# PSUM bank layout redivided between accumulators and transposes, with the matmul unit order rearranged

A Trainium2 kernel in raw Bass, reviewed for correctness before it was run.

## The reference

~~~python
import numpy as np
import jax
import jax.numpy as jnp
def _softmax(x, axis=-1):
    return jax.nn.softmax(x, axis=axis)
def _gelu(x):
    return jax.nn.gelu(x, approximate=True)
def _silu(x):
    return jax.nn.silu(x)
def _sigmoid(x):
    return jax.nn.sigmoid(x)
def _layernorm(x, axis=-1, eps=1e-05):
    m = jnp.mean(x, axis=axis, keepdims=True)
    v = jnp.var(x, axis=axis, keepdims=True)
    return (x - m) / jnp.sqrt(v + eps)
def _scatter_add(tgt, idx, src, axis=0):
    return tgt.at[idx].add(src)
def _segment_sum(src, seg, n):
    return jax.ops.segment_sum(src, seg, n)
kernel_name = 'mk_conv_preact_d1_conv_nchw2048_r2_a66e94'
def setup_inputs(seed: int=0):
    np.random.seed(seed)
    _w = jnp.asarray
    def _rec_inputs():
        import jax
        import jax.numpy as jnp
        _gk = jax.random.key(seed)
        x = -9.26e-05 + 0.9999 * jax.random.normal(jax.random.fold_in(_gk, 1), (4, 1024, 48, 48), jnp.float32)
        return x
    x = _rec_inputs()
    def _L0_conv_setup():
        import jax, jax.numpy as jnp
        import numpy as np
        N, C, H, WD = (4, 1024, 48, 48)
        KH = 9
        key = jax.random.key(seed)
        k1, k2, k3 = jax.random.split(key, 3)
        fea = jax.random.normal(k1, (N, C, H, WD), dtype=jnp.float32)
        W = jax.random.normal(k2, (C, C, KH, 1), dtype=jnp.float32) * 0.01
        b = jax.random.normal(k3, (C,), dtype=jnp.float32) * 0.01
        return {'fea': fea, 'W': W, 'b': b}
    _L0_conv_all = _L0_conv_setup()
    _L0_conv_in = {k: v for k, v in _L0_conv_all.items() if k in ('W', 'b')}
    del _L0_conv_all
    return {'x': x, 'L0_conv_W': _L0_conv_in['W'], 'L0_conv_b': _L0_conv_in['b']}
def reference(x, L0_conv_W, L0_conv_b):
    import jax
    import jax.numpy as jnp
    def _L0_conv_ref(fea, W, b):
        import jax, jax.numpy as jnp
        import numpy as np
        N, C, H, WD = (4, 1024, 48, 48)
        KH = 9
        kh = W.shape[2]
        Wm = W[:, :, (kh - 1) // 2, 0]
        bb = b[None, :, None]
        def step(carry, x):
            new = jax.nn.relu(jnp.einsum('oc,ncw->now', Wm, carry) + bb) + x
            return (new, new)
        xs = jnp.moveaxis(fea, 2, 0)
        _, ys = jax.lax.scan(step, xs[0], xs[1:])
        down = jnp.concatenate([xs[:1], ys], axis=0)
        _, ys2 = jax.lax.scan(step, down[-1], down[:-1], reverse=True)
        stack = jnp.concatenate([ys2, down[-1:]], axis=0)
        return jnp.moveaxis(stack, 0, 2)
    def _gn(v, G=32, eps=1e-05):
        B_, C_, H_, W_ = v.shape
        g = v.reshape(B_, G, C_ // G, H_, W_)
        m = jnp.mean(g, axis=(2, 3, 4), keepdims=True)
        s = jnp.var(g, axis=(2, 3, 4), keepdims=True)
        return ((g - m) / jnp.sqrt(s + eps)).reshape(v.shape)
    def _ln_c(v, eps=1e-06):
        m = jnp.mean(v, axis=1, keepdims=True)
        s = jnp.var(v, axis=1, keepdims=True)
        return (v - m) / jnp.sqrt(s + eps)
    def _ln_t(v, eps=1e-05):
        m = jnp.mean(v, axis=-1, keepdims=True)
        s = jnp.var(v, axis=-1, keepdims=True)
        return (v - m) / jnp.sqrt(s + eps)
    def _to_tokens(v):
        B_, C_, H_, W_ = v.shape
        return v.reshape(B_, C_, H_ * W_).transpose(0, 2, 1)
    def _from_tokens(t, like):
        B_, C_, H_, W_ = like.shape
        return t.transpose(0, 2, 1).reshape(B_, C_, H_, W_)
    x = x + _L0_conv_ref(_gn(x), L0_conv_W, L0_conv_b)
    return x
_drawn_inputs = setup_inputs
def setup_inputs(seed=0):
    import zlib
    import numpy as np
    out = dict(_drawn_inputs(seed))
    spreads = {}
    factors = {'L0_conv_b': 8.0}
    for name, (base, spread) in spreads.items():
        noise = np.random.default_rng([zlib.crc32(name.encode()), seed]).standard_normal(out[name].shape)
        drawn = base * np.exp(spread * noise) if base else spread * noise
        out[name] = jnp.asarray(drawn.astype(out[name].dtype))
    for name, factor in factors.items():
        out[name] = (out[name] * factor).astype(out[name].dtype)
    return out
~~~

## The kernel before

This version failed with a data race:

~~~text
PsumBankConflict: PSUM bank conflict (core 0): PE WRITE(bank4) and the earlier Activation READ(bank4) both use PSUM bank 4, partitions 0-31, and nothing orders them: the earlier instruction is Activation instruction #12 and engine PE is only synchronized with Activation instructions through #5. Two engines may not access one 2048-byte PSUM bank within the same 32-partition quadrant at the same time, reads included and whether or not their bytes overlap (here partitions 0-127 on Activation and 0-127 on PE): the bank is one single-ported RAM per partition and the hardware does not arbitrate. On trn2 the NEFF runs to completion and NRT reports TRAINIUM_NC_ERROR_TYPE_PSUM_COLLISION (NRT_EXEC_COMPLETED_WITH_ERR, code 1004), a colliding read can return corrupted data and a colliding Activation or DVE write is mostly dropped; measured for every pairing of a PE write, an Activation read or write and a DVE read or write in one block, clean across quadrants and across banks. Order the two with a semaphore wait, or put them on different banks. (neuron-cc's scheduler fences such pairs, in a pass concourse does not run; Tile serializes the accesses to each PSUM bank.)
Prior Instruction I-1803 : ACT Activation wait:S[t_ready]>=1 out=[dt.float32r@st_hi_set:[[2048, 128], [256, 2], [1, 128]]] in=[dt.float32@bank4_set:[[512, 128], [1, 256]], 0, 1, 0] func=ActivationFunctionType.Copy  update:S[hi_ready]++1
[cut]
~~~

~~~python
from contextlib import ExitStack
import numpy as np
import concourse.bass as bass
from concourse import mybir
from concourse.alu_op_type import AluOpType as ALU
F32 = mybir.dt.float32
F32R = mybir.dt.float32r
ACT = mybir.ActivationFunctionType
P = 128
K = 8
C = 1024
H = 48
NI = 4
CHUNKS = 3
Q = 64
HALF = 512
PIECE = 256
PIECES = 4
GN_GROUP = 32
NG = C // GN_GROUP
GN_EPS = 1e-5
BN_DIM = 6
TILE_PAIRS = 12
TILES = 6
COL_CHUNKS = 4
LAST_CHUNKS = 8
A_SLOTS = 6
A_OWN = 4
Y_SLOTS = 4
X_SLOTS = 4
ROWS = H - 1
STEPS = CHUNKS * ROWS * 2
G = STEPS // 2
V_POOL = 5
MEMBERS = ((0, 1), (2, 0), (1, 2))
TAKEN = (0, 2, 1)
HOMES = ((3, 1), (2, 0), (1, 2))
SLOTS = 4
UNITS = ((0, 0), (0, 1), (1, 0), (1, 1), (2, 0), (3, 0), (4, 0), (5, 0), (6, 0), (7, 0),
         (2, 1), (3, 1), (4, 1), (5, 1), (6, 1), (7, 1))
TURN_AFTER = {2: (1, 2), 4: (1, 3), 12: (0, 0), 14: (0, 1)}
def steps_of(g):
    lower, upper = MEMBERS[g % 3]
    t = {(2 * g) % 3: 2 * g, (2 * g + 1) % 3: 2 * g + 1}
    return ((lower, t[lower] // 3), (upper, t[upper] // 3))
def is_up(step):
    return step >= ROWS
def row_of(step):
    return 2 * ROWS - 1 - step if is_up(step) else step + 1
def maker(chunk, row):
    if row == 0:
        return (0, chunk) if chunk < 2 else (1, 1)
    g = (3 * (row - 1) + chunk) // 2
    return g + 2, MEMBERS[g % 3].index(chunk)
def build(nc, x_seq, w_t, bias, down_seq, out_seq):
    with ExitStack() as ctx:
        def sb(name, shape, dt=F32):
            return ctx.enter_context(nc.sbuf_tensor(name, shape, dt))
        def sem(name):
            return ctx.enter_context(nc.semaphore(name))
        w_hi = sb("w_hi", [P, K, C], F32R)
        w_lo = sb("w_lo", [P, K, C], F32R)
        st_hi = sb("st_hi", [P, K, SLOTS, Q], F32R)
        st_lo = sb("st_lo", [P, K, SLOTS, Q], F32R)
        area = [sb(f"area{a}", [P, TILE_PAIRS * C]) for a in range(2)]
        a_ring = sb("a_ring", [P, A_OWN * C])
        bias_sb = sb("bias_sb", [P, C])
        bn = sb("bn", [P, NG, TILES * BN_DIM])
        ident = sb("ident", [P, P])
        group_avg = sb("group_avg", [P, P])
        ones = sb("ones", [P, P])
        block_a = sb("block_a", [P, Q])
        block_b = sb("block_b", [P, Q])
        moments = sb("moments", [P, NG, 2])
        delta = sb("delta", [P, NG])
        spread = sb("spread", [P, NG])
        gn_mean = sb("gn_mean", [P, NG])
        gn_var = sb("gn_var", [P, NG])
        gn_root = sb("gn_root", [P, NG])
        gn_std = sb("gn_std", [P, NG])
        gn_rstd = sb("gn_rstd", [P, NG])
        eps = sb("eps", [P, 1])
        table_probe = sb("table_probe", [P, 1])
        bank = [ctx.enter_context(nc.psum_tensor(f"bank{b}", [P, HALF], F32)) for b in range(8)]
        stat_tile = [a[:, :].rearrange("p (j e) -> p j e", j=TILE_PAIRS) for a in area]
        w_raw = [area[0][:, k * C:(k + 1) * C] for k in range(K)]
        def late(i):
            return area[1][:, i * C:(i + 1) * C]
        y_tile = [late(i) for i in range(Y_SLOTS)]
        x_tile = [late(Y_SLOTS + i) for i in range(X_SLOTS)]
        summed = late(Y_SLOTS + X_SLOTS)
        a_tile = [a_ring[:, i * C:(i + 1) * C] for i in range(A_OWN)]
        a_tile += [late(Y_SLOTS + X_SLOTS + 1 + i) for i in range(A_SLOTS - A_OWN)]
        first_x = late(Y_SLOTS + X_SLOTS + 1 + A_SLOTS - A_OWN)
        def acc(g, half):
            return bank[2 * (g % 2) + half]
        def turned(yt, m):
            return bank[4 + 2 * (yt % 2) + m // 4][:, (m % 4) * P:(m % 4 + 1) * P]
        def turned_piece(yt, j, lo, hi):
            b = bank[4 + 2 * (yt % 2) + j // 2]
            v = b[:, (j % 2) * PIECE:(j % 2 + 1) * PIECE].rearrange("p (m s c) -> p m s c", m=2, s=2)
            return v[:, :, lo:hi, :]
        def cols(j):
            return slice(j * PIECE, (j + 1) * PIECE)
        def home(st, yt, j):
            if yt < 2:
                return st[:, 2 * j:2 * j + 2, (0, 2)[yt]:(2, 3)[yt], :]
            lower, upper = HOMES[(yt - 2) % 3]
            if lower < upper:
                return st[:, 2 * j:2 * j + 2, lower:upper + 1, :]
            return st[:, 2 * j:2 * j + 2, lower:(upper - 1 if upper else None):upper - lower, :]
        def halves(yt):
            return (1, 2) if yt == 1 else (0, 2)
        def stationary(st, g, k):
            first = TAKEN[g % 3]
            return st[:, k, first:first + 2, :].rearrange("p s c -> p (s c)")
        def per_group(tile):
            return tile.rearrange("p (i e) -> p i e", e=GN_GROUP)
        def table(t):
            return t[:, :].unsqueeze(2).broadcast_to([P, NG, GN_GROUP])
        stat_loaded = [[sem(f"stat_loaded{a}_{c}") for c in range(COL_CHUNKS)] for a in range(2)]
        last_loaded = [sem(f"last_loaded{c}") for c in range(LAST_CHUNKS)]
        first_loaded = [sem(f"first_loaded{i}") for i in range(2)]
        bias_loaded = sem("bias_loaded")
        w_loaded = [sem(f"w_loaded{k}") for k in range(K)]
        a_loaded = [sem(f"a_loaded{i}") for i in range(A_SLOTS)]
        x_loaded = [sem(f"x_loaded{i}") for i in range(X_SLOTS)]
        d_stored = [sem(f"d_stored{i}") for i in range(Y_SLOTS)]
        out_stored = [sem(f"out_stored{i}") for i in range(X_SLOTS)]
        w_hi_ready = sem("w_hi_ready")
        w_lo_ready = sem("w_lo_ready")
        w_lo_rest_ready = sem("w_lo_rest_ready")
        stats_done = sem("stats_done")
        const_ready = sem("const_ready")
        mask_step = sem("mask_step")
        mask_ready = sem("mask_ready")
        bn_step = sem("bn_step")
        moments_ready = sem("moments_ready")
        mean_summed = sem("mean_summed")
        spread_ready = sem("spread_ready")
        var_summed = sem("var_summed")
        std_ready = sem("std_ready")
        gn_ready = sem("gn_ready")
        p1_centred = sem("p1_centred")
        p1_ready = sem("p1_ready")
        first_centred = sem("first_centred")
        centred = sem("centred")
        xn_ready = sem("xn_ready")
        acc_ready = sem("acc_ready")
        sum_ready = sem("sum_ready")
        y_ready = sem("y_ready")
        t_ready = sem("t_ready")
        hi_ready = sem("hi_ready")
        lo_ready = sem("lo_ready")
        out_ready = sem("out_ready")
        def y_count(g, j):
            return PIECES * (g + 1) + j + 1
        def t_count(yt, j):
            return PIECES * yt + j + 1
        downs = [[not is_up(s) for _, s in steps_of(g)] for g in range(G)]
        stored_rows = {0: (0, 1), 1: (1,)}
        for g in range(G):
            stored_rows[g + 2] = tuple(i for i in range(2) if downs[g][i] and row_of(steps_of(g)[i][1]) < H - 1)
        d_count, so_far = {}, [0] * Y_SLOTS
        for yt in range(G + 2):
            so_far[yt % Y_SLOTS] += 16 * len(stored_rows[yt])
            d_count[yt] = so_far[yt % Y_SLOTS]
        made_out = {}
        for g in range(G):
            made_out[g] = tuple(i for i in range(2) if not downs[g][i] or row_of(steps_of(g)[i][1]) == H - 1)
        outs = [g for g in range(G) if made_out[g]]
        norms = [g for g in range(G) if any(downs[g])]
        assert outs[0] == 69 and all(len(made_out[g]) == 2 for g in outs) and norms == list(range(71))
        def load_step(g):
            made = [maker(c, row_of(s))[0] - 2 for c, s in steps_of(g) if is_up(s)]
            return max([g - A_SLOTS] + [m + 1 for m in made])
        def seq(chunk, row):
            return CHUNKS * row + chunk
        def half(tile, i):
            return tile[i * Q:(i + 1) * Q, :]
        block = ctx.enter_context(nc.Block())
        @block.sync
        def _(sp):
            def load_addend(g):
                for i, (c, s) in enumerate(steps_of(g)):
                    if is_up(s):
                        yt = maker(c, row_of(s))[0]
                        sp.wait_ge(d_stored[yt % Y_SLOTS], d_count[yt])
                        rows = down_seq[seq(c, row_of(s)), :, :]
                    else:
                        rows = x_seq[seq(c, row_of(s)), :, :]
                    sp.dma_start(half(a_tile[g % A_SLOTS], i), rows).then_inc(a_loaded[g % A_SLOTS], 16)
            def stat_source(i, lo, hi):
                j0 = 2 * TILE_PAIRS * i
                return x_seq[j0:j0 + 2 * TILE_PAIRS, :, lo:hi].rearrange("(j t) q e -> (t q) j e", t=2)
            for i in range(TILES - 1):
                for c in range(COL_CHUNKS):
                    if i >= 2:
                        sp.wait_ge(stats_done, (i - 2) * COL_CHUNKS + c + 1)
                    lo, hi = c * C // COL_CHUNKS, (c + 1) * C // COL_CHUNKS
                    sp.dma_start(stat_tile[i % 2][:, :, lo:hi], stat_source(i, lo, hi)
                                 ).then_inc(stat_loaded[i % 2][c], 16)
            for g in range(A_OWN):
                load_addend(g)
            for c in range(LAST_CHUNKS):
                if c % 2 == 0:
                    sp.wait_ge(stats_done, (TILES - 3) * COL_CHUNKS + c // 2 + 1)
                lo, hi = c * C // LAST_CHUNKS, (c + 1) * C // LAST_CHUNKS
                sp.dma_start(stat_tile[1][:, :, lo:hi], stat_source(TILES - 1, lo, hi)).then_inc(last_loaded[c], 16)
            sp.wait_ge(stats_done, (TILES - 1) * COL_CHUNKS)
            for k in range(K):
                sp.dma_start(w_raw[k], w_t[k]).then_inc(w_loaded[k], 16)
            sp.wait_ge(stats_done, (TILES - 1) * COL_CHUNKS + LAST_CHUNKS)
            for i, (yt, c) in enumerate(((0, 0), (0, 1), (1, 0), (1, 2))):
                dst = y_tile[0] if yt == 0 else first_x
                sp.dma_start(half(dst, i % 2), x_seq[c, :, :]).then_inc(first_loaded[yt], 16)
            for g in range(A_OWN, A_SLOTS):
                load_addend(g)
            sp.wait_ge(y_ready, PIECES)
            for i, c in enumerate((0, 1)):
                sp.dma_start(down_seq[c, :, :], half(y_tile[0], i)).then_inc(d_stored[0], 16)
            sp.wait_ge(p1_ready, 1)
            sp.dma_start(down_seq[2, :, :], half(y_tile[1], 1)).then_inc(d_stored[1], 16)
            def store_out(g):
                sp.wait_ge(out_ready, outs.index(g) + 1)
                for i, (c, s) in enumerate(steps_of(g)):
                    sp.dma_start(out_seq[seq(c, row_of(s)), :, :], half(x_tile[g % X_SLOTS], i)
                                 ).then_inc(out_stored[g % X_SLOTS], 16)
            for g in range(G):
                sp.wait_ge(y_ready, y_count(g, PIECES - 1))
                for i in stored_rows[g + 2]:
                    c, s = steps_of(g)[i]
                    yt = g + 2
                    sp.dma_start(down_seq[seq(c, row_of(s)), :, :], half(y_tile[yt % Y_SLOTS], i)
                                 ).then_inc(d_stored[yt % Y_SLOTS], 16)
                for to in range(g, min(G, g + A_SLOTS + 1)):
                    if to >= A_SLOTS and load_step(to) == g:
                        load_addend(to)
                if g - 1 in outs:
                    store_out(g - 1)
                to = g + 2
                if to in outs:
                    before = outs.index(to) // X_SLOTS
                    if before:
                        sp.wait_ge(out_stored[to % X_SLOTS], 32 * before)
                    for i, (c, s) in enumerate(steps_of(to)):
                        sp.dma_start(half(x_tile[to % X_SLOTS], i), x_seq[seq(c, row_of(s)), :, :]
                                     ).then_inc(x_loaded[to % X_SLOTS], 16)
            store_out(G - 1)
            for i in range(X_SLOTS):
                sp.wait_ge(out_stored[i], 32 * len([g for g in outs if g % X_SLOTS == i]))
        @block.gpsimd
        def _(pool):
            pool.memset(ones[:, :], 1.0).then_inc(mask_step, 1)
            pool.memset(block_a[:, :], 1.0 / GN_GROUP).then_inc(mask_step, 1)
            pool.memset(block_b[:, :], 1.0 / GN_GROUP).then_inc(mask_step, 1)
            pool.wait_ge(mask_step, 3)
            pool.affine_select(out=ident[:, :], in_=ones[:, :], pattern=[[-1, P]], compare_op=ALU.is_equal,
                               fill=0.0, base=0, channel_multiplier=1).then_inc(mask_ready, 1)
            def of_images(tile, pattern, base, mult):
                v = tile[:, :].rearrange("p (n w) -> p n w", n=NI)
                return pool.affine_select(out=v, in_=v, pattern=pattern, compare_op=ALU.is_ge, fill=0.0,
                                          base=base, channel_multiplier=mult)
            w = Q // NI
            of_images(block_a, [[-w, NI], [0, w]], 0, 1).then_inc(mask_step, 1)
            of_images(block_b, [[-w, NI], [0, w]], -Q, 1).then_inc(mask_step, 1)
            pool.wait_ge(mask_step, 5)
            of_images(block_a, [[w, NI], [0, w]], w - 1, -1).then_inc(mask_step, 1)
            of_images(block_b, [[w, NI], [0, w]], Q + w - 1, -1).then_inc(mask_step, 1)
            pool.wait_ge(mask_step, 7)
            for i in range(2):
                pool.tensor_tensor(group_avg[:, i * Q:(i + 1) * Q], block_a[:, :], block_b[:, :],
                                   ALU.add).then_inc(mask_ready, 1)
            for k in range(V_POOL):
                pool.wait_ge(w_hi_ready, k + 1)
                pool.tensor_tensor(w_lo[:, k, :], w_raw[k], w_hi[:, k, :].bitcast(F32),
                                   ALU.subtract).then_inc(w_lo_ready, 1)
            pool.wait_ge(gn_ready, 1)
            def normalise(g):
                pool.wait_ge(a_loaded[g % A_SLOTS], 32 * (g // A_SLOTS + 1))
                parts = Q * sum(downs[g])
                assert downs[g][0]
                t = per_group(a_tile[g % A_SLOTS])[0:parts]
                pool.tensor_tensor(t, t, table(gn_mean)[0:parts], ALU.subtract).then_inc(centred, 1)
                pool.wait_ge(centred, g + 1)
                pool.tensor_tensor(t, t, table(gn_rstd)[0:parts], ALU.mult).then_inc(xn_ready, 1)
            def first_tile():
                pool.wait_ge(first_loaded[1], 32)
                pool.tensor_tensor(per_group(y_tile[1]), per_group(first_x), table(gn_mean),
                                   ALU.subtract).then_inc(p1_centred, 1)
                pool.wait_ge(p1_centred, 1)
                pool.tensor_tensor(per_group(y_tile[1]), per_group(y_tile[1]), table(gn_rstd),
                                   ALU.mult).then_inc(p1_ready, 1)
            def output(g):
                n = outs.index(g)
                pool.wait_ge(x_loaded[g % X_SLOTS], 32 * (n // X_SLOTS + 1))
                pool.wait_ge(y_ready, y_count(g, PIECES - 1))
                t = x_tile[g % X_SLOTS]
                pool.tensor_tensor(t, t, y_tile[(g + 2) % Y_SLOTS], ALU.add).then_inc(out_ready, 1)
            first_tile()
            for g in norms:
                normalise(g)
            for g in outs:
                output(g)
        @block.scalar
        def _(act):
            act.dma_start(bias_sb[:, :], bias[0:1, :].broadcast_to([P, C])).then_inc(bias_loaded, 16)
            act.wait_ge(const_ready, 1)
            act.activation(table_probe[:, :], eps[:, 0:1], ACT.Sqrt)
            for k in range(2):
                act.wait_ge(w_loaded[k], 16)
                act.activation(w_hi[:, k, :], w_raw[k], ACT.Copy).then_inc(w_hi_ready, 1)
            act.wait_ge(var_summed, 1)
            act.activation(gn_std[:, :], bank[7][:, 0:NG], ACT.Sqrt, bias=eps[:, 0:1]).then_inc(std_ready, 1)
            for k in range(2, K):
                act.wait_ge(w_loaded[k], 16)
                act.activation(w_hi[:, k, :], w_raw[k], ACT.Copy).then_inc(w_hi_ready, 1)
            def split_hi(yt, j):
                act.wait_ge(t_ready, t_count(yt, j))
                act.activation(home(st_hi, yt, j), turned_piece(yt, j, *halves(yt)), ACT.Copy).then_inc(hi_ready, 1)
            for yt in range(G + 1):
                for j in range(PIECES):
                    split_hi(yt, j)
        @block.vector
        def _(dve):
            dve.memset(eps[:, :], GN_EPS).then_inc(const_ready, 1)
            def group_stats(i, lo, hi):
                for n in range(lo, hi):
                    final = dve.bn_stats(bn[:, n, i * BN_DIM:(i + 1) * BN_DIM],
                                         stat_tile[i % 2][:, :, n * GN_GROUP:(n + 1) * GN_GROUP])
                return final
            for i in range(TILES - 1):
                for c in range(COL_CHUNKS):
                    dve.wait_ge(stat_loaded[i % 2][c], 16 * (i // 2 + 1))
                    group_stats(i, c * NG // COL_CHUNKS, (c + 1) * NG // COL_CHUNKS).then_inc(stats_done, 1)
            def group_moments(c):
                dve.wait_ge(stats_done, (TILES - 1) * COL_CHUNKS + c + 1)
                for n in range(c * NG // LAST_CHUNKS, (c + 1) * NG // LAST_CHUNKS):
                    final = dve.bn_aggr(moments[:, n, :], bn[:, n, :])
                final.then_inc(moments_ready, 1)
            for c in range(LAST_CHUNKS):
                dve.wait_ge(last_loaded[c], 16)
                group_stats(TILES - 1, c * NG // LAST_CHUNKS, (c + 1) * NG // LAST_CHUNKS).then_inc(stats_done, 1)
                if c >= 1:
                    group_moments(c - 1)
            group_moments(LAST_CHUNKS - 1)
            dve.wait_ge(mean_summed, 1)
            dve.wait_ge(moments_ready, LAST_CHUNKS)
            dve.tensor_tensor(delta[:, :], moments[:, :, 0], bank[6][:, 0:NG], ALU.subtract).then_inc(bn_step, 1)
            dve.wait_ge(bn_step, 1)
            dve.tensor_tensor(spread[:, :], delta[:, :], delta[:, :], ALU.mult).then_inc(bn_step, 1)
            dve.wait_ge(bn_step, 2)
            dve.tensor_tensor(spread[:, :], spread[:, :], moments[:, :, 1], ALU.add).then_inc(spread_ready, 1)
            dve.tensor_copy(gn_mean[:, :], bank[6][:, 0:NG]).then_inc(bn_step, 1)
            dve.wait_ge(var_summed, 1)
            dve.wait_ge(std_ready, 1)
            dve.reciprocal(gn_root[:, :], gn_std[:, :]).then_inc(bn_step, 1)
            dve.tensor_scalar(gn_var[:, :], bank[7][:, 0:NG], GN_EPS, None, ALU.add).then_inc(bn_step, 1)
            dve.wait_ge(bn_step, 4)
            dve.tensor_tensor(spread[:, :], gn_root[:, :], gn_root[:, :], ALU.mult).then_inc(bn_step, 1)
            dve.wait_ge(bn_step, 6)
            dve.scalar_tensor_tensor(out=delta[:, :], in0=spread[:, :], scalar=-0.5, in1=gn_var[:, :],
                                     op0=ALU.mult, op1=ALU.mult).then_inc(bn_step, 1)
            dve.wait_ge(bn_step, 7)
            dve.scalar_tensor_tensor(out=gn_rstd[:, :], in0=delta[:, :], scalar=1.5, in1=gn_root[:, :],
                                     op0=ALU.add, op1=ALU.mult).then_inc(gn_ready, 1)
            def split_lo(yt, j):
                dve.wait_ge(hi_ready, t_count(yt, j))
                dve.tensor_tensor(home(st_lo, yt, j), turned_piece(yt, j, *halves(yt)),
                                  home(st_hi, yt, j).bitcast(F32), ALU.subtract).then_inc(lo_ready, 1)
            dve.wait_ge(gn_ready, 1)
            dve.wait_ge(first_loaded[0], 32)
            per = PIECE // GN_GROUP
            for j in range(PIECES):
                t = per_group(y_tile[0])[:, j * per:(j + 1) * per]
                dve.tensor_tensor(t, t, table(gn_mean)[:, j * per:(j + 1) * per], ALU.subtract
                                  ).then_inc(first_centred, 1)
                dve.wait_ge(first_centred, j + 1)
                dve.tensor_tensor(t, t, table(gn_rstd)[:, j * per:(j + 1) * per], ALU.mult).then_inc(y_ready, 1)
            for j in range(PIECES):
                split_lo(0, j)
            for k in range(V_POOL, K):
                dve.wait_ge(w_hi_ready, k + 1)
                dve.tensor_tensor(w_lo[:, k, :], w_raw[k], w_hi[:, k, :].bitcast(F32),
                                  ALU.subtract).then_inc(w_lo_rest_ready, 1)
            for j in range(PIECES):
                split_lo(1, j)
            dve.wait_ge(bias_loaded, 16)
            def add_row(g, j):
                yt = g + 2
                dve.tensor_tensor(summed[:, cols(j)], acc(g, j // 2)[:, (j % 2) * PIECE:(j % 2 + 1) * PIECE],
                                  bias_sb[:, cols(j)], ALU.add).then_inc(sum_ready, 1)
                if j == 0:
                    if any(downs[g]):
                        dve.wait_ge(xn_ready, g + 1)
                    if not all(downs[g]):
                        dve.wait_ge(a_loaded[g % A_SLOTS], 32 * (g // A_SLOTS + 1))
                    if yt >= Y_SLOTS:
                        dve.wait_ge(d_stored[yt % Y_SLOTS], d_count[yt - Y_SLOTS])
                    if g - Y_SLOTS in outs:
                        dve.wait_ge(out_ready, outs.index(g - Y_SLOTS) + 1)
                dve.wait_ge(sum_ready, PIECES * g + j + 1)
                dve.scalar_tensor_tensor(out=y_tile[yt % Y_SLOTS][:, cols(j)], in0=summed[:, cols(j)], scalar=0.0,
                                         in1=a_tile[g % A_SLOTS][:, cols(j)], op0=ALU.max, op1=ALU.add
                                         ).then_inc(y_ready, 1)
            for g in range(G):
                for o in range(2):
                    dve.wait_ge(acc_ready, 2 * g + o + 1)
                    for j in (2 * o, 2 * o + 1):
                        add_row(g, j)
                    if g < G - 1:
                        for j in (2 * o, 2 * o + 1):
                            split_lo(g + 2, j)
        @block.tensor
        def _(pe):
            pe.wait_ge(mask_ready, 3)
            pe.wait_ge(moments_ready, LAST_CHUNKS)
            pe.matmul(bank[6][:, 0:NG], group_avg[:, :], moments[:, :, 0], start=True, stop=True
                      ).then_inc(mean_summed, 1)
            pe.wait_ge(spread_ready, 1)
            pe.matmul(bank[7][:, 0:NG], group_avg[:, :], spread[:, :], start=True, stop=True
                      ).then_inc(var_summed, 1)
            def turn(yt, j):
                for m in (2 * j, 2 * j + 1):
                    final = pe.transpose(turned(yt, m), y_tile[yt % Y_SLOTS][:, m * P:(m + 1) * P], ident[:, :])
                final.then_inc(t_ready, 1)
            def unit(g, k, o):
                final = k == K - 1
                if (k, o) in ((k, 0),):
                    pe.wait_ge(hi_ready, t_count(g + 1 if g else 0, k // 2))
                if g == 0 and o == 0:
                    pe.wait_ge(w_hi_ready, k + 1)
                out, span = acc(g, o)[:, :], slice(o * HALF, (o + 1) * HALF)
                pe.matmul(out, stationary(st_hi, g, k), w_hi[:, k, span], start=(k == 0), stop=False)
                if g == 0 and o == 0:
                    if k < V_POOL:
                        pe.wait_ge(w_lo_ready, k + 1)
                    else:
                        pe.wait_ge(w_lo_rest_ready, k - V_POOL + 1)
                pe.matmul(out, stationary(st_hi, g, k), w_lo[:, k, span], start=False, stop=False)
                if o == 0:
                    pe.wait_ge(lo_ready, t_count(g + 1 if g else 0, k // 2))
                last = pe.matmul(out, stationary(st_lo, g, k), w_hi[:, k, span], start=False, stop=final)
                if final:
                    last.then_inc(acc_ready, 1)
            for j in range(PIECES):
                pe.wait_ge(y_ready, j + 1)
                turn(0, j)
            for g in range(G):
                for n, (k, o) in enumerate(UNITS):
                    unit(g, k, o)
                    if g == 0 and n in (6, 8):
                        pe.wait_ge(p1_ready, 1)
                        for j in ((0, 1), (2, 3))[n == 8]:
                            turn(1, j)
                    if n in TURN_AFTER:
                        before, j = TURN_AFTER[n]
                        of = g - before
                        if 0 <= of < G - 1:
                            pe.wait_ge(y_ready, y_count(of, j))
                            turn(of + 2, j)
def kernel(x, L0_conv_W, L0_conv_b):
    import concourse.bacc as bacc
    from concourse.bass_utils import run_bass_kernel_spmd
    x, w, b = np.asarray(x), np.asarray(L0_conv_W), np.asarray(L0_conv_b)
    N, C_, H_, W = x.shape
    tap = (w.shape[2] - 1) // 2
    w16 = W // CHUNKS
    x_seq = np.ascontiguousarray(x.reshape(N, C_, H_, CHUNKS, w16).transpose(2, 3, 0, 4, 1)).reshape(H_ * CHUNKS, Q, C_)
    w_t = np.ascontiguousarray(w[:, :, tap, 0].T).reshape(K, P, C_)
    bias = np.ascontiguousarray(b.reshape(1, C_))
    nc = bacc.Bacc("TRN2", target_bir_lowering=False, num_devices=1)
    arrays = {"x_seq": x_seq, "w_t": w_t, "bias": bias}
    ins = [nc.dram_tensor(name, a.shape, F32, kind="ExternalInput").ap() for name, a in arrays.items()]
    down_seq = nc.dram_tensor("down_seq", x_seq.shape, F32, kind="Internal").ap()
    out_seq = nc.dram_tensor("out_seq", x_seq.shape, F32, kind="ExternalOutput").ap()
    build(nc, *ins, down_seq, out_seq)
    got = run_bass_kernel_spmd(nc, [arrays], core_ids=[0]).results[0]["out_seq"]
    return np.ascontiguousarray(got.reshape(H_, CHUNKS, N, w16, C_).transpose(2, 4, 0, 1, 3)).reshape(N, C_, H_, W)
~~~

## The change

The change gives every 256-column transposed piece its own PSUM bank, in a ring of six (`T_BANKS = 6`), so that PE can transpose one piece while ScalarE and VectorE read another. To free those banks, the accumulators shrink from two pairs, alternating with the parity of `g`, to one pair: `bank[0]` for output half 0 and `bank[1]` for half 1. `UNITS` is reordered so that each step starts with four half-0 units and reaches half 1 later. This gives VectorE time to drain the previous step's half 1.

~~~diff
--- before.py
+++ after.py
@@ -26,8 +26,9 @@
 LAST_CHUNKS = 8
 A_SLOTS = 6
 A_OWN = 4
 Y_SLOTS = 4
+T_BANKS = 6
 X_SLOTS = 4
 ROWS = H - 1
 STEPS = CHUNKS * ROWS * 2
 G = STEPS // 2
@@ -35,9 +36,9 @@
 MEMBERS = ((0, 1), (2, 0), (1, 2))
 TAKEN = (0, 2, 1)
 HOMES = ((3, 1), (2, 0), (1, 2))
 SLOTS = 4
-UNITS = ((0, 0), (0, 1), (1, 0), (1, 1), (2, 0), (3, 0), (4, 0), (5, 0), (6, 0), (7, 0),
+UNITS = ((0, 0), (1, 0), (2, 0), (3, 0), (0, 1), (1, 1), (4, 0), (5, 0), (6, 0), (7, 0),
          (2, 1), (3, 1), (4, 1), (5, 1), (6, 1), (7, 1))
 TURN_AFTER = {2: (1, 2), 4: (1, 3), 12: (0, 0), 14: (0, 1)}
 def steps_of(g):
     lower, upper = MEMBERS[g % 3]
@@ -91,16 +92,15 @@
         summed = late(Y_SLOTS + X_SLOTS)
         a_tile = [a_ring[:, i * C:(i + 1) * C] for i in range(A_OWN)]
         a_tile += [late(Y_SLOTS + X_SLOTS + 1 + i) for i in range(A_SLOTS - A_OWN)]
         first_x = late(Y_SLOTS + X_SLOTS + 1 + A_SLOTS - A_OWN)
-        def acc(g, half):
-            return bank[2 * (g % 2) + half]
+        def acc(half):
+            return bank[half]
         def turned(yt, m):
-            return bank[4 + 2 * (yt % 2) + m // 4][:, (m % 4) * P:(m % 4 + 1) * P]
+            return bank[2 + (PIECES * yt + m // 2) % T_BANKS][:, (m % 2) * P:(m % 2 + 1) * P]
         def turned_piece(yt, j, lo, hi):
-            b = bank[4 + 2 * (yt % 2) + j // 2]
-            v = b[:, (j % 2) * PIECE:(j % 2 + 1) * PIECE].rearrange("p (m s c) -> p m s c", m=2, s=2)
-            return v[:, :, lo:hi, :]
+            b = bank[2 + (PIECES * yt + j) % T_BANKS]
+            return b[:, 0:PIECE].rearrange("p (m s c) -> p m s c", m=2, s=2)[:, :, lo:hi, :]
         def cols(j):
             return slice(j * PIECE, (j + 1) * PIECE)
         def home(st, yt, j):
             if yt < 2:
@@ -387,9 +387,9 @@
                 split_lo(1, j)
             dve.wait_ge(bias_loaded, 16)
             def add_row(g, j):
                 yt = g + 2
-                dve.tensor_tensor(summed[:, cols(j)], acc(g, j // 2)[:, (j % 2) * PIECE:(j % 2 + 1) * PIECE],
+                dve.tensor_tensor(summed[:, cols(j)], acc(j // 2)[:, (j % 2) * PIECE:(j % 2 + 1) * PIECE],
                                   bias_sb[:, cols(j)], ALU.add).then_inc(sum_ready, 1)
                 if j == 0:
                     if any(downs[g]):
                         dve.wait_ge(xn_ready, g + 1)
@@ -429,9 +429,9 @@
                 if (k, o) in ((k, 0),):
                     pe.wait_ge(hi_ready, t_count(g + 1 if g else 0, k // 2))
                 if g == 0 and o == 0:
                     pe.wait_ge(w_hi_ready, k + 1)
-                out, span = acc(g, o)[:, :], slice(o * HALF, (o + 1) * HALF)
+                out, span = acc(o)[:, :], slice(o * HALF, (o + 1) * HALF)
                 pe.matmul(out, stationary(st_hi, g, k), w_hi[:, k, span], start=(k == 0), stop=False)
                 if g == 0 and o == 0:
                     if k < V_POOL:
                         pe.wait_ge(w_lo_ready, k + 1)
~~~

## The check

The check is the build for the chip, then a run in the instruction-level simulator with its race detector on. The run must end, and the outputs must be finite and agree with the reference within bounds. The ways it can end:

A. it passes
B. a data race: two accesses to the same memory (SBUF, PSUM or DRAM) that nothing orders, a PSUM bank conflict among them
C. a semaphore race: a wait that different increments can meet, or an increment or clear that is not ordered with a wait and can change what the wait sees
D. deadlock or hang: instructions wait on each other for ever, whether the build finds the cycle, the simulator stops, or the run times out
E. NaN or inf turns up in an output or on the way
F. wrong values: finite, but they differ from the reference by more than the check allows
G. a read of memory that was never written or still holds another tile's data, or an access out of bounds
H. the build refuses the kernel: no space, an operand or instruction that the hardware rules do not allow, or a check of the builder such as low-precision accumulation
I. the chip stops the program with an error

## The review, before the run

**Transpose ring (the old failure).** Piece (yt, j) goes to `bank[2 + (PIECES * yt + j) % T_BANKS]`, and `turned` and `turned_piece` agree on the bank and on columns 0 to 255.
- yt=0 uses banks 2, 3, 4, 5; yt=1 uses 6, 7, 2, 3; yt=2 uses 4, 5, 6, 7.
- A bank returns after six pieces, so `turn(g+2, j)` replaces (g,2), (g,3), (g+1,0) or (g+1,1). Step g≥1 has waited `hi_ready` and `lo_ready` up to `t_count(g+1, 3)` by unit n=9, before its turns at n=12 and n=14. Safe.
- At g=0, `turn(1,2)` reuses bank 2 after n=8, where unit (6,0) has waited for count 4. Safe.
- The ScalarE and VectorE reads of one piece are ordered by `dve.wait_ge(hi_ready, t_count(yt, j))`.

**Banks 6 and 7 after the statistics.** VectorE's last reads precede `gn_ready` through `bn_step`, and ScalarE's read precedes `std_ready`. PE has waited for `y_ready`, which follows both. Safe.

**Accumulator bank 0.** `add_row(g,0)` and `add_row(g,1)` read it. PE waits `y_count(g,1)` after n=14 of step g, before unit (0,0) of step g+1. That `y_ready` increment follows the `sum_ready` wait for the same piece, so both reads are complete. Safe.

**Accumulator bank 1: the place that deserves the least trust.** `add_row(g,2)` and `add_row(g,3)` read it. The next writer is unit (0,1) of step g+1, now at n=4.

`TURN_AFTER` is handled after `unit(g, k, o)`, so its entry for 4 waits only once the unit at n=4 has been issued. For g=1 the PE stream is:
1. Units (0,0), (1,0), (2,0).
2. Wait `y_ready >= y_count(0,2) = 7`, then `turn(2,2)`.
3. Unit (3,0), which waits `hi_ready` and `lo_ready >= t_count(2,1) = 10`.
4. Unit (0,1), whose `start=True` matmul writes all 512 columns of `bank[1]`.
5. Only then wait `y_ready >= y_count(0,3) = 8`.

VectorE's stream is: read of bank 1 for j=2, its `scalar_tensor_tensor` raising `y_ready` to 7, then the `tensor_tensor` of `add_row(0,3)` reading `bank[1][:, 256:512]`. PE is synchronized only through the increment to 7, one instruction before that last read.

No other wait closes the gap:
- `lo_ready` 10 comes from `split_lo(2,1)`, issued in the o=0 half before either bank-1 read.
- Units with o=1 have no `hi_ready` or `lo_ready` wait.
- The next `lo_ready` wait, for 11, is at n=6, too late.

The old layout covered this because step g+1 wrote the other bank pair. With one pair the dependency is one step long. VectorE probably finishes the read while PE runs its earlier matmuls, but that is timing and not an order. The Trainium skill's PSUM page says engines sharing a bank and quadrant must be semaphore-guarded, because the hardware neither arbitrates nor stalls. A detector that follows semaphores should report the pair at g=1 and again at later steps.

**Deadlock.** At g=0, n=6 and n=8 are still (4,0) and (6,0), so `turn(1, ·)` stays in place. Units (2,0) and (3,0) now come earlier and need `split_lo(g+1,1)`. VectorE issues it before waiting for the second `acc_ready` of step g−1. `acc_ready` still rises for half 0 at n=9 and for half 1 at n=15. No cycle.

**Stationary slots.** `split_hi(g+2,0)` overwrites k=0,1 after n=12, and those units end at n=5. Piece 1 overwrites k=2,3 after n=14, and those end at n=11. Safe.

**Accumulation flags and shapes.** Halves and transposes sit in different banks, so one `start` cannot clear another group's written-bits. Each output is 512 fp32, exactly one bank. The arithmetic is unchanged apart from interleaving between banks.

**Repair.** PE can wait for `y_count(g-1, 3)` before unit (0,1), for example with the piece-3 turn after n=3.

Chances: A 6%, B 89%, C 1%, D 1%, E 0.5%, F 1%, G 0.5%, H 0.5%, I 0.5%.

Forecast: B

## The result

The version failed with a data race.

~~~text
PsumBankConflict: PSUM bank conflict (core 0): PE WRITE(bank1) and the earlier DVE READ(bank1) both use PSUM bank 1, partitions 0-31, and nothing orders them: the earlier instruction is DVE instruction #262 and engine PE is only synchronized with DVE instructions through #261. Two engines may not access one 2048-byte PSUM bank within the same 32-partition quadrant at the same time, reads included and whether or not their bytes overlap (here partitions 0-127 on DVE and 0-127 on PE): the bank is one single-ported RAM per partition and the hardware does not arbitrate. On trn2 the NEFF runs to completion and NRT reports TRAINIUM_NC_ERROR_TYPE_PSUM_COLLISION (NRT_EXEC_COMPLETED_WITH_ERR, code 1004), a colliding read can return corrupted data and a colliding Activation or DVE write is mostly dropped; measured for every pairing of a PE write, an Activation read or write and a DVE read or write in one block, clean across quadrants and across banks. Order the two with a semaphore wait, or put them on different banks. (neuron-cc's scheduler fences such pairs, in a pass concourse does not run; Tile serializes the accesses to each PSUM bank.)
Prior Instruction I-3272 : DVE TensorTensor out=[dt.float32@area1_set+8960:[[12288, 128], [1, 256]]] in=[dt.float32@bank1_set+256:[[512, 128], [1, 256]], dt.float32@bias_sb_set+768:[[1024, 128], [1, 256]]] op=AluOpType.add  update:S[sum_ready]++1
Current Instruction I-6837 :  PE Matmult out=[dt.float32@bank1_set:[[512, 128], [1, 512]]] in=[dt.float32r@w_hi_set+512:[[8192, 128], [1, 512]], dt.float32r@st_hi_set+128:[[2048, 128], [1, 128]]] start_tensor_calc=True stop_tensor_calc=False tile_size=(128, 128) tile_position=(0, 0) 
~~~

## The repair

A later version passed the same check. Against the failing version:

~~~diff
--- before.py
+++ after.py
@@ -426,7 +426,9 @@
                 final.then_inc(t_ready, 1)
             def unit(g, k, o):
                 final = k == K - 1
-                if (k, o) in ((k, 0),):
+                if k == 0 and g >= 1:
+                    pe.wait_ge(sum_ready, PIECES * (g - 1) + 2 * o + 2)
+                if o == 0:
                     pe.wait_ge(hi_ready, t_count(g + 1 if g else 0, k // 2))
                 if g == 0 and o == 0:
                     pe.wait_ge(w_hi_ready, k + 1)
~~~

## Why

**The fault.** The change replaces `return bank[2 * (g % 2) + half]` with `return bank[half]`. Half 1 of every step now accumulates in `bank[1]`, so step g overwrites what VectorE read for step g-1. With two pairs, the next writer of that bank came two steps later, after PE's `y_count(g, 3)` wait in the step between. No new wait came with the shorter reuse distance.

**PE's order at g=1.** `UNITS` puts (0,1) at n=4. `TURN_AFTER` is consulted only after `unit(g, k, o)`:
1. After n=2, PE waits `y_ready >= y_count(0, 2)`, which is 4·1 + 2 + 1 = 7, and runs `turn(2, 2)`.
2. At n=3, unit (3,0) waits for `hi_ready` and `lo_ready` at `t_count(2, 1)` = 10.
3. At n=4, unit (0,1) issues its `start=(k == 0)` matmul into `bank[1]`. With o=1 and g=1 it has no wait of its own.
4. Only after that unit does PE wait `y_count(0, 3)` = 8.

**VectorE's order at g=0.** `add_row(0, 2)` reads `bank[1]`, and its `scalar_tensor_tensor` raises `y_ready` to 7. The next instruction is the `tensor_tensor` of `add_row(0, 3)`, reading `bank[1]` from column 256. Count 7 says nothing about that read. `lo_ready` 10 is earlier still, from `split_lo(2, 1)`.

**The match with the message.** The prior instruction reads `bank1_set+256` with `bias_sb_set+768`, which is piece j=3. The PE instruction reads `w_hi_set+512`, which is k=0, o=1. Its stationary operand, `st_hi_set+128`, is slot 2 at k=0, so `TAKEN[g % 3]` is 2 and g mod 3 is 1.

VectorE's instructions, counted from one without waits, give:
- 1 memset, 192 `bn_stats` and 32 `bn_aggr`, ending at #225;
- 9 normalisation instructions, ending at #234;
- 8 on the first tile, ending at #242;
- 4 `split_lo`, 3 `w_lo` and 4 `split_lo`, ending at #253.

In step 0, `add_row(0, 0)` and `add_row(0, 1)` end at #257 and two `split_lo` at #259. `add_row(0, 2)` is #260 and #261, and the read in `add_row(0, 3)` is #262. The tool says that PE is synchronized through #261 and that the unordered read is #262. That places the pair at the read of g=0 and the write of g=1.

**The repair.** The lines that cure it are `if k == 0 and g >= 1:` and `pe.wait_ge(sum_ready, PIECES * (g - 1) + 2 * o + 2)`. `sum_ready` is raised by the accumulator read itself, once per piece and only by VectorE. For g=1, o=1 the wait is for 4, which #262 supplies. In general 4(g-1) + 4 means all four reads of the previous step are complete. This is a true order on the reading instruction, so it cures the race and does not merely silence the check.

The same wait with o=0 asks for 4(g-1) + 2. That was already implied by the wait for `y_count(g-1, 1)` after n=14 of the previous step, so for `bank[0]` it is redundant. Replacing `if (k, o) in ((k, 0),):` with `if o == 0:` changes nothing, since the two tests are equal.

No cycle arises. The read of `add_row(g-1, 3)` needs `acc_ready` from step g-1, which PE has issued earlier, and nothing from PE in step g. The later version passed.

**Not settled.** The message reports one conflict. By the code the same pattern recurs in every later step, but no run shows it. The message also does not say whether the two accesses overlapped in time. Moving the piece-3 turn ahead of unit (0,1) was not run.

## On a chip

Yes, whenever the accesses meet: the Trainium skill's "PSUM — Partial Sum Buffer" page says such a collision ends in status 1004 and that colliding reads mostly return wrong data. The code adds a second harm, since a `start=True` matmul landing before the read destroys step g-1's sums. Whether the timing brings them together was not run on a chip.

## The review in hindsight

The review was right, and named the two instructions that the tool then reported. The deciding step was the PE stream for g=1, which placed the `y_ready` wait for 8 after the issue of unit (0,1) and found that count 7 is raised "one instruction before that last read". The tool's #261 and #262 are exactly that gap.

It also closed the other candidates: `lo_ready` 10 is too early, and the wait for 11 comes only at n=6.

One safe argument has a hole. For the transpose ring it says "Step g≥1 has waited `hi_ready` and `lo_ready` up to `t_count(g+1, 3)`". That does not cover `turn(2, 2)` and `turn(2, 3)`, which replace pieces (1,0) and (1,1), because step 0 waits only to count 4. Unit (0,0) at g=1 closes it with its waits for 9, so the conclusion stands.

Its proposed fix, a wait for `y_count(g-1, 3)` before unit (0,1), orders the same read one VectorE instruction later than the repair's `sum_ready` wait. It was not run.

## What to carry to other kernels

When a change reduces the number of buffers, find for each one the last read by each engine before its next write and the semaphore count that proves that read complete. A wait that was early enough for a reuse two trips away may come too late for a reuse one trip away. Check whether a wait stands before or after the write in the issuing engine's own stream, and whether the count it waits for comes from the last read or from the instruction just before it. The most direct guard is an increment carried by the read itself.
